# A change to a kernel

A Trainium2 kernel in raw Bass. Each change is traced through the code before it is run; then its result is given, and at the end why.

## The inputs

From the reference program:

~~~python
kernel_name = 'mk_perceiver_d2_seqx_r4_8c0ce6'
~~~

The reference program's inputs, by name, type and shape:

~~~text
x: float32 [2, 256, 256]
ctx_1024: float32 [2, 4096, 256]
mask_1x1xSxS2_ik1: int32 [1, 1, 256, 4096]
L0_xattn_wq: float32 [256, 256]
L0_xattn_wk: float32 [256, 256]
L0_xattn_wv: float32 [256, 256]
L0_xattn_wo: float32 [256, 256]
L0_xattn_rel_bias: float32 [32, 16]
L0_attn_W_in: float32 [256, 1024]
L0_attn_conv_w: float32 [512, 1, 4]
L0_attn_conv_b: float32 [512]
L0_attn_W_x: float32 [512, 33]
L0_attn_A_log: float32 [512, 16]
L0_attn_D_param: float32 [512]
L0_attn_W_out: float32 [512, 256]
L0_ffn_W_r: float32 [256, 256]
L0_ffn_W_k: float32 [256, 256]
L0_ffn_W_v: float32 [256, 256]
L0_ffn_mu_r: float32 [256]
L0_ffn_mu_k: float32 [256]
L1_xattn_Wq: float32 [256, 256]
L1_xattn_bq: float32 [256]
L1_xattn_Wk: float32 [256, 256]
L1_xattn_bk: float32 [256]
L1_xattn_Wv: float32 [256, 256]
L1_xattn_bv: float32 [256]
L1_xattn_Wo: float32 [256, 256]
L1_xattn_bo: float32 [256]
L1_attn_time_decay: float32 [256]
L1_attn_time_first: float32 [256]
L1_attn_key_w: float32 [256, 256]
L1_attn_value_w: float32 [256, 256]
L1_attn_recep_w: float32 [256, 256]
L1_attn_out_w: float32 [256, 256]
L1_ffn_w_gate: float32 [1024, 256]
L1_ffn_w_up: float32 [1024, 256]
L1_ffn_w_down: float32 [256, 1024]
~~~

## The kernel

This version passes the check below. Parts that the changes do not touch are left out, as marked.

~~~python
from contextlib import ExitStack
import numpy as np
import concourse.bass as bass
from concourse import mybir
F32 = mybir.dt.float32
BF16 = mybir.dt.bfloat16
I32 = mybir.dt.int32
ALU = mybir.AluOpType
ACT = mybir.ActivationFunctionType
AX = mybir.AxisListType
B, T, D = 2, 256, 256
S = 4096
H, DH = 16, 16
R = B * T
RT = R // 128
KC = D // 128
CH = 512
NCH = B * S // CH
HG = 4
NG = H // HG
NT = S // 128
QT = NT // 4
VW = DH + 1
ROWS = 6 * DH
KROWS = ROWS + 3
DI = 512
DC = DI // 128
NS = 16
NB = 32
TW = 384
RW = 640
VEC = 640
FI = 1024
FC = FI // 128
MASKED = -1e20
LOWEST = -3.0e38
ROUND = 12582912.0
EPS = 1e-5
UNITS = 2 * HG * (S // CH)
STEPS = 2 * NG
UNITS_AT = (((1, 1, 1),) + ((1, 2, 2), (1, 1, 2)) * 6 + ((1, 0, 1), (1, 1, 2), (0, 0, 1)),
# ... lines 42 to 47 stand in the diff
DONE = [total(L, OWN, ROWS_AT) for L in range(2)]
def units_at(L, k, j, part):
    first = total(L, OWN if j >= OWN else 0, j) + sum(UNITS_AT[L][j][:part])
    first, k = (first, k + 2) if j >= OWN else (first + LEAD[L], k + 1)
    return [(k, first + m) for m in range(UNITS_AT[L][j][part] if k < STEPS else 0)]
def rows_before(L, k):
    return min(UNITS * (k + 1) + DONE[L], UNITS * STEPS)
def bank_turn(L, n):
    return n + max(0, n - DONE[L]) // UNITS
def unit(u):
    q, r = divmod(u, UNITS // 4)
    hh, r = divmod(r, 4)
    tt, c2 = divmod(r, 2)
    return q, hh, tt, 2 * q + c2
def build(nc, A, out):
    ctx = ExitStack()
    with ctx:
        def sb(name, shape, dt):
            return ctx.enter_context(nc.sbuf_tensor(name, shape, dt))
        sems = {}
        def sem(name):
            if name not in sems:
                sems[name] = ctx.enter_context(nc.semaphore(name))
            return sems[name]
        k_dram = [nc.dram_tensor(f"k_parts{L}", (H, 3 * DH, B * S), BF16, kind="Internal").ap() for L in range(2)]
        v_dram = [nc.dram_tensor(f"v_ones{L}", (NG, 128, B * NT * HG * VW), F32, kind="Internal").ap() for L in range(2)]
        q_dram = [nc.dram_tensor(f"q_parts{L}", (3, H * DH, R), BF16, kind="Internal").ap() for L in range(2)]
        bias_dram = nc.dram_tensor("bias_vectors", (H, 128 + 2 * VEC), F32, kind="Internal").ap()
        x = sb("x", [128, RT, D], F32)
        xn = sb("xn", [128, RT, D], F32)
        xnT = sb("xnT", [128, KC, R], F32)
        wo_pad = sb("wo_pad", [128, NG, D], F32)
        identf = sb("identf", [128, 128], F32)
        identb = sb("identb", [128, 128], BF16)
        zsel = sb("zsel", [128, HG], F32)
        onesf = sb("onesf", [128, 128], F32)
        bcself = sb("bcself", [96, 32], F32)
        bcsel = sb("bcsel", [96, 32], BF16)
        stats = sb("stats", [128, RT, 6], F32)
        mv = sb("mv", [128, RT, 2], F32)
        vare = sb("vare", [128, RT], F32)
        nhalf = sb("nhalf", [128, RT], F32)
        rstd = sb("rstd", [128, RT], F32)
        mx = sb("mx", [128, 8, 8], F32)
        mneg = sb("mneg", [128, 8], F32)
        mres = sb("mres", [128, 8], F32)
        mparts = sb("mparts", [128, 3, 8], BF16)
        zr = sb("zr", [128, 64], F32)
        cols = sb("cols", [128, 64], F32)
        fsc = sb("fsc", [128, 48], F32)
        acoef = sb("acoef", [128, DC * NS], F32)
        Kz = [sb(f"Kz{b}", [128, HG, S], BF16) for b in range(B)]
        Tz = sb("Tz", [128, H * 3 * CH], BF16)
        Vz = sb("Vz", [128, B, NT * HG * VW], F32)
        Qz = sb("Qz", [128, H * R], BF16)
        Pz = sb("Pz", [128, 8960], F32)
        OT = sb("OT", [128, NG, R], F32)
        PS = ctx.enter_context(nc.psum_tensor("PS", [128, 8, 512], F32))
        K0, K1 = (Kz[b][:, :, :].rearrange("p h s -> p (h s)").bitcast(F32) for b in range(B))
        Vf = Vz[:, :, :].rearrange("p a b -> p (a b)")
# ... lines 108 to 115 stand in the diff
            o = 2048 + 1536 * s + 256 * (3 * half + part)
            return Pz[:, o:o + 256].bitcast(BF16)
        def kres(half):
            return Pz[:, 5120 + 512 * half:5632 + 512 * half]
        def vb(s):
            return Pz[:, 6144 + 1088 * s:6144 + 1088 * s + 1088].rearrange("p (g w) -> p g w", g=NG)
        def tile3(zone, o, c, n):
            return zone[:, o:o + c * n].rearrange("p (c n) -> p c n", c=c)
        wk = [tile3(Vf, 0, KC, D), tile3(K0, 0, KC, D)]
        wv = [tile3(Vf, 512, KC, D), tile3(K0, 512, KC, D)]
        wq = [tile3(Vf, 1024, KC, D), tile3(Pz, 1536, KC, D)]
        win = tile3(K0, 1536, KC, 2 * DI)
        wx = tile3(K0, 3584, DC, 2 * NS + 1)
        wout = tile3(K0, 3716, DC, D)
        wr = tile3(Pz, 0, KC, D)
        wkey = tile3(Pz, 512, KC, D)
        wval = tile3(Pz, 1024, KC, D)
        relb = Vf[0:NB, 1600:1600 + H]
        onehot = Vf[0:NB, 1664:1664 + 2 * VEC]
        bvec = OTf[0:H, 128:128 + 2 * VEC]
        bpad = Vf[0:H, 2944:2944 + 128 + 2 * VEC]
        bias_rows = Tz[:, 4 * S:4 * S + 2 * HG * RW].bitcast(F32).rearrange("p (h n) -> p h n", n=RW)
        bias_cols = Tz[:, 4 * S + 2 * HG * RW:4 * S + 2 * HG * (RW + TW)].bitcast(F32).rearrange("p (h n) -> p h n", n=TW)
        bjunk = Pz[:, 8320:8320 + CH].bitcast(BF16).rearrange("p (a n) -> p a n", a=2)
        qf = [tile3(K1, 0, 2, R), tile3(Pz, 2048, 2, R)]
        qr = [tile3(K1, 1024, 2, R), tile3(Pz, 3072, 2, R)]
        qpart = [[tile3(z, o + 512 * a, 2, R // 2).bitcast(BF16) for a in range(3)] for z, o in ((K1, 2048), (Qf, 0))]
        bo_row = Pz[:, 8640:8896]
        maskall = Tz[:, 0:4 * S]
        masks = Tz[:, 0:2 * S].rearrange("p (t s) -> p t s", t=2)
        maskTs = Tz[:, 2 * S:4 * S].rearrange("p (i t) -> p i t", i=NT)
# ... lines 147 to 153 stand in the diff
        uu = tile3(K1, 4120, DC, R)
        dt = K1[:, 6168:6680]
        abar = [PS[:, 2 + m_ % 2, :] for m_ in range(DC)]
        dbx = [tile3(Vf, 2048, DC, R), tile3(K1, 2072, DC, R)]
        res = tile3(Qf, 0, DC, R)
        Bc = [Qf[:, 2048:2560], Qf[:, 2560:3072]]
        tmp = Qf[:, 3072:3584]
        tmp2 = Qf[:, 3584:4096]
        hc = tile3(OTf, 0, DC, R)
        bcp = Tz[0:96, 24064:24576]
        bt32 = Pz[0:32, 8320:8576].bitcast(BF16)
        yg = tile3(K1, 0, DC, R)
        xcd = hc
        ysum = [PS[:, m_, :] for m_ in range(2)] + \
            [Tz[:, 4 * S + 1024 * m_:4 * S + 1024 * m_ + 1024].bitcast(F32) for m_ in range(2)]
        xr = tile3(Vf, 0, KC, R)
        xk = tile3(Vf, 1024, KC, R)
        rg = tile3(Vf, 2048, RT, D)
        ka = tile3(Qf, 0, KC, R)
        kq = tile3(Qf, 1024, KC, R)
        gated = tile3(Qf, 2048, RT, D)
        CB, CD, CW = 0, 4, 8
        CMR, CMK, CNR, CNK = 24, 26, 28, 30
        CBQ, CBK, CBV = 32, 34, 36
        CTD, CTF, CDP = 40, 42, 44
        def col(c):
            return cols[:, c:c + 1]
        block = ctx.enter_context(nc.Block())
        chain = [0]
        def mark(i_):
            chain[0] += 1
            i_.then_inc(sem("dve_chain"), 1)
        def settle(e):
            e.wait_ge(sem("dve_chain"), chain[0])
        def link(e, i_):
# ... lines 189 to 195 left out
        def kv_store(e, L, i, s):
            c = 2 * i + s
            for half in range(2):
                e.wait_ge(sem(f"kv_lo{half}"), c + NCH * L + 2)
                for part in range(3):
                    dst = k_dram[L].rearrange("h (a d) s -> h a d s", a=3)[8 * half:8 * half + 8, part, :, bass.ds(c * CH, CH)]
                    e.dma_start(dst, kb(s, half, part)).then_inc(sem(f"kv_kstored{s}"), 16)
# ... lines 203 to 206 left out
        def kv_pe(e, L, i, s, between=None):
# ... lines 208 to 226 left out
        def kv_value_tile(s, half, st):
            t = 2 * half + st
            to = vb(s).rearrange("p g (t h w) -> p g t h w", t=4, w=VW)[:, :, t, :, 0:DH]
            return to, PS[:, 6, st * D:st * D + D].rearrange("p (g h d) -> p g h d", g=NG, d=DH)
# ... lines 231 to 237 left out
        def kv_act_values(e, L, i, s, half):
# ... lines 239 to 242 left out
            for st in range(2):
                to, of = kv_value_tile(s, half, st)
                e.activation(to, of, ACT.Identity).then_inc(sem("kv_vcopied"), 1)
# ... lines 246 to 255 left out
        def kv_dve(e, L, i, s, between=None):
            c = 2 * i + s + NCH * L
            for half in range(2):
# ... lines 259 to 271 left out
                if half == 1 and L == 0:
                    e.wait_ge(sem(f"kv_vstored{s}"), 16 * (i + NCH // 2 * L + 1))
                    e.wait_ge(sem("kv_vps"), 2 * c + 2)
                    for st in range(2):
                        to, of = kv_value_tile(s, half, st)
                        e.tensor_copy(to, of).then_inc(sem("kv_vcopied"), 1)
# ... lines 278 to 285 left out
        def kv_begin(e, L):
            for s in range(2):
                v = vb(s).rearrange("p g (t w) -> p g t w", w=VW)
                for g in range(NG):
                    e.memset(v[:, g, :, DH:VW], 1.0).then_inc(sem("kv_ones"), 1)
            e.wait_ge(sem("kv_ones"), 2 * NG * (L + 1))
        def kv_credits(e):
            for half in range(2):
                e.sem_inc(sem(f"kv_res{half}"), 1)
                e.sem_inc(sem(f"kv_lo{half}"), 1)
            e.sem_inc(sem("kv_vcopied"), 2)
            for s in range(2):
                e.sem_inc(sem(f"kv_kstored{s}"), 96)
                e.sem_inc(sem(f"kv_vstored{s}"), 16)
# ... lines 300 to 341 left out
                                         ALU.add, ALU.mult))
            settle(e)
            e.tensor_copy(qpart[L][0], qf[L]).then_inc(sem("q_part"), 1)
            e.wait_ge(sem("q_part"), 3 * L + 1)
            link(e, e.tensor_tensor(qr[L], qf[L], qpart[L][0], ALU.subtract))
            e.tensor_copy(qpart[L][1], qr[L]).then_inc(sem("q_part"), 1)
            e.wait_ge(sem("q_part"), 3 * L + 2)
            e.tensor_tensor(qpart[L][2], qr[L], qpart[L][1], ALU.subtract).then_inc(sem("q_part"), 1)
        def q_store(e, L):
            for part in range(3):
                e.wait_ge(sem("q_part"), 3 * L + part + 1)
                e.dma_start(q_dram[L][part].rearrange("(h p) r -> p h r", h=2), qpart[L][part])\
                    .then_inc(sem("q_stored"), 16)
        def q_load(e, L, g):
            e.wait_ge(sem("q_stored"), 3 * 16 * (L + 1))
            for rows, part in enumerate([0, 0, 0, 1, 1, 2]):
                to = Qz[DH * rows:DH * rows + DH, HG * R * g:HG * R * g + HG * R].rearrange("p (h r) -> p h r", h=HG)
                of = q_dram[L][part, HG * DH * g:HG * DH * g + HG * DH, :].rearrange("(h d) r -> d h r", d=DH)
                e.dma_start(to, of).then_inc(sem(f"q_loaded{g}"), 16)
        UBANK = (4, 5, 7)
        def at_group(g, scale, more=0):
            return g[0] * scale + (g[1] * scale + more)
        def at_step(L, g, b, scale, more=0):
            return at_group(g, 2 * scale, (2 * NG * L + b) * scale + more)
        def at_load_keys(e, L, g, b, q):
            w = S // 4
            for rows in (3 * DH, 2 * DH, DH):
                r0 = {3: 0, 2: 3, 1: 5}[rows // DH] * DH
                src = k_dram[L][bass.ds(at_group(g, HG), HG), 0:rows, b * S + q * w:b * S + q * w + w]
                e.dma_start(Kz[b][r0:r0 + rows, :, q * w:q * w + w], src.rearrange("h r s -> r h s"))\
                    .then_inc(sem(f"at_k{b}{q}"), 16)
        def at_load_values(e, L, g, b, q):
            w = QT * HG * VW
            o = b * NT * HG * VW + q * w
            src = v_dram[L][bass.ds(at_group(g, 1), 1), :, o:o + w].rearrange("g p w -> (g p) w")
# ... lines 377 to 383 stand in the diff
                    also(q)
        def unit_bank(L, k, u):
            return UBANK[bank_turn(L, UNITS * k + u) % 3]
        def rows_bank(L, k):
            return UBANK[(rows_before(L, k) + k) % 3]
        def at_count(L, k, scale, more=0):
            return (STEPS * L + k) * scale + more
        def at_pe_unit(e, L, k, u, bank=None):
            g, b = divmod(k, 2)
            q, hh, tt, c = unit(u)
            if u % (UNITS // 4) == 0:
                e.wait_ge(sem(f"at_k{b}{q}"), 48 * (NG * L + g + 1))
            if b == 0 and u == 0:
                e.wait_ge(sem(f"q_loaded{g}"), 6 * 16 * (L + 1))
            n = UNITS * k + u
            since = (n - DONE[L]) % UNITS if n >= UNITS + DONE[L] else UNITS
            if since == 2:
                e.wait_ge(sem("at_qrows"), at_count(L, k - 1, 2, 2))
            else:
                e.wait_ge(sem("at_seen"), at_count(L, k, UNITS, u + 1 + (since < 2)))
            o = (HG * g + hh) * R + b * T + tt * 128
            e.matmul(PS[:, unit_bank(L, k, u) if bank is None else bank, :], Qz[0:ROWS, o:o + 128],
                     Kz[b][0:ROWS, hh, c * CH:c * CH + CH], start=True, stop=True).then_inc(sem("at_unit"), 1)
        def at_pe_rows(e, L, k):
            e.wait_ge(sem("at_mparts"), at_count(L, k, 1, 1))
            e.wait_ge(sem("at_seen"), at_count(L, 0, UNITS, rows_before(L, k) + 1))
            for hh in range(HG):
                p0 = 96 - 32 * (hh // 2)
                for tt in range(2):
                    o = (hh % 2) * T + tt * 128
                    m = e.matmul(PS[p0:p0 + 3, rows_bank(L, k), o:o + 128], mparts[:, :, 2 * hh + tt], identb[:, :],
                                 start=True, stop=True)
            m.then_inc(sem("at_rows"), 1)
        def at_pe_scores(e, L, k, i):
            g, b = divmod(k, 2)
            if i == 0:
                e.wait_ge(sem("at_qrows"), at_count(L, k, 2, 2))
            e.wait_ge(sem("at_exp"), at_count(L, k, NT, i + 1))
            for hh in range(HG):
                bank = 2 * (i % 2) + hh // 2
                o = (hh % 2) * T
                if L == 1 and hh % 2 == 0 and (i % 2 or i < 2):
                    e.matmul(PS[:, bank, :].rearrange("p (h t) -> p h t", h=2), identb[:, :],
                             maskTs[:, i:i + 1, :].broadcast_to([128, 2, T]), start=True, stop=False,
                             skip_group_check=True)
                elif L == 1 and hh == 0:
                    e.wait_ge(sem("at_masked"), at_count(0, k, NT // 2 - 1, i // 2))
                q = (HG * g + hh) * R + b * T
                m = e.matmul(PS[:, bank, o:o + T], Kz[b][0:KROWS, hh, i * 128:i * 128 + 128], Qz[0:KROWS, q:q + T],
                             start=(L == 0), stop=True, skip_group_check=True)
            m.then_inc(sem("at_scores"), 1)
        def at_pe_values(e, L, k, i):
            g, b = divmod(k, 2)
            if i == 0:
                e.wait_ge(sem("at_ocopied"), at_count(L, k, 1, 2))
            if i % QT == 0:
                e.wait_ge(sem(f"at_v{b}{i // QT}"), 16 * (NG * L + g + 1))
            e.wait_ge(sem("at_exp"), at_count(L, k, NT, i + 3))
# ... lines 442 to 448 stand in the diff
            for kk, u in units_at(L, k, j, part):
                at_pe_unit(e, L, kk, u)
        def at_pe_step(e, L, k):
            for j in range(NT // 2):
                if j == ROWS_AT and k + 1 < STEPS:
                    at_pe_rows(e, L, k + 1)
                for part in range(2):
                    at_pe_units(e, L, k, j, part)
                    if j < NT // 2 - 1:
                        at_pe_scores(e, L, k, 2 * j + 2 + part)
                    elif k + 1 < STEPS:
                        at_pe_scores(e, L, k + 1, part)
# ... lines 461 to 468 stand in the diff
            ps = PS[:, unit_bank(L, k, u) if bank is None else bank, :]
            if L == 0 and b == 0 and u == 0:
                e.wait_ge(sem("bias_rows"), 16 * (g + 1))
            e.wait_ge(sem("at_unit"), at_count(L, k, UNITS, u + 1))
            to = mx[:, 2 * hh + tt, c:c + 1]
            if L == 0 and c == 0:
                o = RW - CH - 128 * (1 - tt)
                e.sem_inc(sem("at_turn"), 1)
                e.tensor_tensor_reduce(bjunk[:, u // 2 % 2, :], ps, bias_rows[:, hh, o:o + CH][:, ::-1], 1.0, LOWEST,
                                       ALU.add, ALU.max, to).then_inc(sem("at_seen"), 1)
            elif L == 0:
                e.tensor_reduce(to, ps, AX.X, ALU.max).then_inc(sem("at_seen"), 1)
            else:
                e.sem_inc(sem("at_turn"), 1)
                e.tensor_tensor_reduce(junk[:, u % 3, :], ps, masks[:, tt, c * CH:c * CH + CH], 1.0, LOWEST,
                                       ALU.add, ALU.max, to).then_inc(sem("at_seen"), 1)
        def at_dve_bias(e, k, i):
            if k % 2 == 0 and i == 0:
                e.wait_ge(sem("bias_cols"), 16 * (k // 2 + 1))
            t0 = 128 if i == 2 else 0
            o = TW // 3 * i
            e.wait_ge(sem("at_scores"), at_count(0, k, NT, i + 1))
            for half in range(2):
                ps = PS[:, 2 * (i % 2) + half, :].rearrange("p (h t) -> p h t", t=T)[:, :, t0:T]
                e.tensor_tensor(ps, ps, bias_cols[:, 2 * half:2 * half + 2, o:o + T - t0][:, :, ::-1], ALU.add)\
                    .then_inc(sem("at_biased"), 1)
        def at_dve_units(e, L, k, j, part):
            for kk, u in units_at(L, k, j, part):
                at_dve_unit(e, L, kk, u)
        def at_dve_step(e, L, k):
            for j in range(NT // 2):
                if j == OWN and k + 1 < STEPS:
                    at_dve_top(e, L, k + 1)
                for part in range(2):
                    at_dve_units(e, L, k, j, part)
                    if L == 0 and j == 0 and part == 0:
                        at_dve_bias(e, k, 2)
                    if L == 0 and j == NT // 2 - 1 and k + 1 < STEPS:
                        at_dve_bias(e, k + 1, part)
                at_dve_units(e, L, k, j, 2)
        def at_dve_top(e, L, k):
            e.wait_ge(sem("at_seen"), at_count(L, k, UNITS, UNITS + 3))
            e.tensor_reduce(mneg[:, :], mx[:, :, :], AX.X, ALU.max, negate=True).then_inc(sem("at_top"), 1)
            e.wait_ge(sem("at_top"), at_count(L, k, 4, 1))
            e.tensor_copy(mparts[:, 0, :], mneg[:, :]).then_inc(sem("at_top"), 1)
            e.wait_ge(sem("at_top"), at_count(L, k, 4, 2))
            e.tensor_tensor(mres[:, :], mneg[:, :], mparts[:, 0, :], ALU.subtract).then_inc(sem("at_top"), 1)
            e.wait_ge(sem("at_top"), at_count(L, k, 4, 3))
            e.tensor_copy(mparts[:, 1, :], mres[:, :]).then_inc(sem("at_top"), 1)
            e.wait_ge(sem("at_top"), at_count(L, k, 4, 4))
            e.tensor_tensor(mparts[:, 2, :], mres[:, :], mparts[:, 1, :], ALU.subtract)\
                .then_inc(sem("at_mparts"), 1)
        def at_act_rows(e, L, k):
            g, b = divmod(k, 2)
            e.wait_ge(sem("at_rows"), at_count(L, k, 1, 1))
            for m_ in range(2):
                p0 = 96 - 32 * m_
                o = (HG * g + 2 * m_) * R
                to = Qz[96:99, o:o + 2 * R].rearrange("p (h r) -> p h r", h=2)
                e.activation(to[:, :, b * T:b * T + T], PS[p0:p0 + 3, rows_bank(L, k), :].rearrange("p (h t) -> p h t", h=2),
# ... lines 529 to 535 stand in the diff
        def at_act_step(e, L, k):
            for i in range(NT):
                if i == NT - 2 and k + 1 < STEPS:
# ... lines 539 to 554 stand in the diff
                    e.activation(PS[:, 0:2, :].rearrange("p a (h t) -> p (a h) t", h=2),
                                 maskTs[:, i + 2:i + 3, :].broadcast_to([128, HG, T]), ACT.Identity)\
                        .then_inc(sem("at_masked"), 1)
                if i == 1 and k:
                    at_act_out(e, L, k - 1)
                if i == NT - 6 and L == 1 and k == STEPS - 1:
                    tm_act_decay(e)
# ... lines 562 to 568 stand in the diff
            return bass.AP(of.tensor, of.offset + more, [[1, 128], [128 + 2 * VEC, HG], [1, width]])
        def bias_load_rows(e, g, first=False):
            if not first:
                e.wait_ge(sem("at_seen"), at_step(0, (g[0], g[1] - 1), 1, UNITS, UNITS // 4 + 3))
            e.dma_start(bias_rows, bias_table(g, 0, RW)).then_inc(sem("bias_rows"), 16)
        def bias_load_cols(e, g, first=False):
            if not first:
                e.wait_ge(sem("at_biased"), at_step(0, (g[0], g[1] - 1), 1, 6, 6))
            e.dma_start(bias_cols, bias_table(g, 128 + VEC + 1, TW)).then_inc(sem("bias_cols"), 16)
        def at_load_all(e):
            with e.Fori(1, NG) as g:
                at_load(e, 1, (g, 0), 0)
                at_load(e, 1, (g, 0), 1)
        def at_load_all_and_masks(e):
            for g in range(1, NG):
                def masks_of(b):
                    return (lambda q: mask_load(e, 8 * (g - 1) + 4 * b + q)) if g < 3 else None
                bias_load_rows(e, (0, g))
                at_load(e, 0, (0, g), 0, masks_of(0))
                bias_load_cols(e, (0, g))
                at_load(e, 0, (0, g), 1, masks_of(1))
        def at_pe(e, L):
            if L == 1:
                for u in range(UNITS):
                    at_pe_unit(e, L, 0, u)
            for u in range(DONE[L]):
                at_pe_unit(e, L, 1, u)
            at_pe_rows(e, L, 0)
            e.wait_ge(sem("at_ones"), B * HG * (L + 1))
            for u in range(DONE[L], DONE[L] + 2):
                at_pe_unit(e, L, 1, u)
            for i in range(2):
                at_pe_scores(e, L, 0, i)
            for u in range(DONE[L] + 2, LEAD[L]):
                at_pe_unit(e, L, 1, u)
# ... lines 604 to 626 left out
        def at_act_ones(e, b, hh):
            e.activation(Kz[b][ROWS:KROWS, hh, :], onesf[ROWS:KROWS, 0:1].broadcast_to([3, S]), ACT.Identity)\
                .then_inc(sem("at_ones"), 1)
        def at_act(e, L):
            if L == 1:
                e.wait_ge(sem("rows_proj"), PROJ["ssm"] + RT)
                e.wait_ge(sem("mask_done"), 16)
                for hh in range(HG):
                    for b in range(B):
                        at_act_ones(e, b, hh)
# ... lines 637 to 640 left out
        FIN_PARTS = [(g, 0, R) for g in range(NG - 1)] + [(NG - 1, 0, T), (NG - 1, T, R)]
        FIN_ROWS = [(g, r) for g in range(NG) for r in range(RT) if (g, r) < (NG - 1, RT // 2)]
        zwide = Tz[:, 22528:22528 + 2 * R].bitcast(F32)
        def fin_pe_sums(e, L, n):
            g, lo, hi = FIN_PARTS[n]
            e.wait_ge(sem("at_ocopied"), at_count(L, 2 * g + 2 * hi // R, 1, 2))
# ... lines 647 to 658 left out
        def fin_pe_rows(e, L, g, r):
            e.wait_ge(sem("fin_o"), len(FIN_PARTS) * L + g + 1 + (g == NG - 1 and r >= RT // 2))
            m = e.matmul(PS[:, 4 + r // 2, (r % 2) * D:(r % 2) * D + D], OT[:, g, r * 128:r * 128 + 128],
                         wo_pad[:, g, :], start=(g == 0 and r % 2 == 0), stop=(g == NG - 1), skip_group_check=True)
            if g == NG - 1:
# ... lines 664 to 673 left out
        def fin_pe(e, L):
            fin_pe_sums(e, L, 4)
            fin_pe_spread(e, L, 4)
            for r in range(RT // 2, RT):
                fin_pe_rows(e, L, NG - 1, r)
# ... lines 679 to 777 left out
        def ssm_act(e):
# ... lines 779 to 792 left out
            e.activation(tmp2, tmp, ACT.Exp, scale=-1.0).then_inc(sem("ssm_abs"), 1)
# ... lines 794 to 802 left out
            def decays(n, ms):
                for m_ in ms:
                    e.wait_ge(sem("ssm_scan"), 4 * n + m_ + 1)
                    e.activation(v3(abar[m_])[:, :, 1:T], v3(dt)[:, :, 1:T], ACT.Exp,
# ... lines 807 to 823 left out
        def ssm_pool(e):
            e.memset(xin[:, :, :, 0:3], 0.0).then_inc(sem("ssm_pad"), 1)
            e.wait_ge(sem("ssm_pad"), 1)
            e.sem_inc(sem("ssm_bcopied"), 1)
            e.sem_inc(sem("ssm_bfree"), 8)
            e.sem_inc(sem("ssm_scan"), 2)
            e.sem_inc(sem("ssm_hc"), 8)
# ... lines 831 to 846 left out
        def ssm_dve(e):
            e.wait_ge(sem("ssm_pad"), 1)
            for j in range(4):
                for m_ in range(DC):
                    src = xin[:, m_, :, j:j + T]
                    to = xc[:, m_, :].rearrange("p (b t) -> p b t", b=B)
                    if j == 0:
                        e.wait_ge(sem("ssm_xr"), m_ + 1)
                        e.tensor_scalar(to, src, col(CW + 4 * m_), col(CB + m_), ALU.mult, ALU.add)\
                            .then_inc(sem("ssm_conv"), 1)
                    else:
                        e.wait_ge(sem("ssm_conv"), DC * (j - 1) + m_ + 1)
                        e.scalar_tensor_tensor(out=to, in0=src, scalar=col(CW + 4 * m_ + j), in1=to,
                                               op0=ALU.mult, op1=ALU.add).then_inc(sem("ssm_conv"), 1)
            for m_ in range(DC):
                to, done = (xcd[:, m_, :], "ssm_xcd") if m_ < 2 else (ysum[m_], f"ssm_hfree{m_}")
                e.wait_ge(sem("ssm_xc"), m_ + 1)
                e.tensor_scalar(to, xc[:, m_, :], col(CD + m_), None, ALU.mult).then_inc(sem(done), 1)
# ... lines 865 to 904 left out
        def mask_load(e, p):
            if p >= 2:
                e.wait_ge(sem("mask_done"), p - 1)
            e.dma_start(maski[p % 2], A["mask_pieces"][p]).then_inc(sem(f"mask_ld{p % 2}"), 16)
        def mask_pool(e):
            for s in range(2):
                e.wait_ge(sem(f"kv_kstored{s}"), 96 * 9)
            for p in range(16):
                e.wait_ge(sem(f"mask_ld{p % 2}"), 16 * (p // 2 + 1))
                e.tensor_scalar(maskall[:, p * 1024:p * 1024 + 1024], maski[p % 2], 0.0, MASKED,
                                ALU.is_equal, ALU.mult).then_inc(sem("mask_done"), 1)
        def mix_dve(e):
# ... lines 917 to 921 left out
            for c in range(KC):
                for j, (to, mu) in enumerate(((xr, CNR), (xk, CNK))):
                    tb = to[:, c, :].rearrange("p (b t) -> p b t", b=B)
# ... lines 925 to 947 left out
            for r in range(RT):
                for c in range(KC):
                    m = e.matmul(PS[:, (5, 7)[r // 2], (r % 2) * D:(r % 2) * D + D], xr[:, c, r * 128:r * 128 + 128],
                                 wr[:, c, :], start=(c == 0), stop=(c == KC - 1))
                m.then_inc(sem("mix_rps"), 1)
            proj_pe(e, lambda m_, r: ka[:, m_, r * 128:r * 128 + 128], wval, KC, "mix_ka", 0)
        def mix_act(e):
            for m_ in range(2):
                e.wait_ge(sem("mix_k"), m_ + 1)
                e.activation(kq[:, m_, :], PS[:, m_, :], ACT.Relu).then_inc(sem("mix_relu"), 1)
            for rr in range(RT // 2):
                e.wait_ge(sem("mix_rps"), 2 * rr + 2)
                e.activation(rg[:, 2 * rr:2 * rr + 2, :], PS[:, (5, 7)[rr], :].rearrange("p (r d) -> p r d", r=2),
                             ACT.Sigmoid).then_inc(sem("mix_r"), 1)
        wval1 = tile3(K0, 0, KC, D)
        wrec1 = tile3(K0, 512, KC, D)
        wout1 = tile3(K0, 1024, KC, D)
        AW = T + 1
        e1, e2, e1b, e2b, rden = (tile3(K0, 1536 + 512 * j, KC, T) for j in range(5))
        pp = K0[:, 4096:4096 + KC * AW].rearrange("p (c t) -> p c t", c=KC)
        bb = K0[:, 4612:4612 + KC * AW].rearrange("p (c t) -> p c t", c=KC)
        ww = tile3(K0, 5128, KC, T)
        pmx = tile3(K0, 5640, KC, T)
        zeros = K0[:, 6152:6152 + T]
        dpb = tile3(K0, 6408, KC, T)
        den = tile3(K0, 6920, KC, T)
        aa = K1[:, 0:KC * B * AW].rearrange("p (c b t) -> p c b t", c=KC, b=B)
        rs = tile3(K1, 1032, KC, R)
        d1 = tile3(K1, 2056, KC, R)
        t1 = tile3(K1, 3080, KC, R)
        t2 = tile3(K1, 4104, KC, R)
        def fb(t):
            return t.unsqueeze(1).broadcast_to([128, B, T])
        def v3(t):
            return t.rearrange("p (b t) -> p b t", b=B)
# ... lines 983 to 989 stand in the diff
                step(e.memset(bb[:, c, 0:1], 0.0))
                step(e.tensor_scalar(dpb[:, c, :], zeros, col(CDP + c), None, ALU.add))
                step(e.tensor_tensor_scan(pp[:, c, 1:AW], dpb[:, c, :], zeros, pp[:, c, 0:1], ALU.add, ALU.add))
            for k, (ct, fa, fb_) in enumerate(((CTF, e1, e2), (CTD, e1b, e2b))):
                for c in range(KC):
                    step(e.tensor_scalar(ww[:, c, :], pp[:, c, 0:T], col(ct + c), None, ALU.add))
                    step(e.tensor_tensor(pmx[:, c, :], pp[:, c, 0:T], ww[:, c, :], ALU.max))
                    step(e.tensor_tensor(fa[:, c, :], pp[:, c, 0:T], pmx[:, c, :], ALU.subtract))
                    step(e.tensor_tensor(fb_[:, c, :], ww[:, c, :], pmx[:, c, :], ALU.subtract))
            e.sem_inc(sem("tm_exponents"), 1)
            e.wait_ge(sem("tm_factors"), 4)
            for c in range(KC):
                step(e.tensor_tensor_scan(bb[:, c, 1:AW], e1b[:, c, :], e2b[:, c, :], 0.0, ALU.mult, ALU.add))
                step(e.tensor_tensor(den[:, c, :], e1[:, c, :], bb[:, c, 0:T], ALU.mult))
                step(e.tensor_tensor(den[:, c, :], den[:, c, :], e2[:, c, :], ALU.add))
                step(e.tensor_scalar(den[:, c, :], den[:, c, :], 1e-6, None, ALU.add))
                step(e.reciprocal(rden[:, c, :], den[:, c, :]))
        def tm_act_decay(e):
            e.wait_ge(sem("tm_exponents"), 1)
            for t in (e1, e2, e1b, e2b):
                f = t.rearrange("p c t -> p (c t)")
                e.activation(f, f, ACT.Exp).then_inc(sem("tm_factors"), 1)
        def tm_pe(e):
            e.wait_ge(sem("ln_T"), 10)
            e.wait_ge(sem("ld_tm"), 48)
            for w, bank, name in ((wval1, 2, "tm_v"), (wrec1, 4, "tm_r")):
                for m_ in range(2):
                    for c in range(KC):
                        m = e.matmul(PS[:, bank + m_, :], w[:, c, m_ * 128:m_ * 128 + 128], xnT[:, c, :],
                                     start=(c == 0), stop=(c == KC - 1))
                    m.then_inc(sem(name), 1)
            proj_pe(e, lambda m_, r: t1[:, m_, r * 128:r * 128 + 128], wout1, KC, "tm_w", 0)
        def tm_act(e):
            for m_ in range(2):
# ... lines 1024 to 1049 left out
        wst = [OTf[:, :], Pz[:, 4096:6144], Pz[:, 6144:8192]]
        WQ = [("w_down", downq), ("w_gate", gateq), ("w_up", upq)]
# ... lines 1052 to 1054 left out
        def wq_act(e):
            for j in range(3):
                e.wait_ge(sem(f"wq_ld{j}"), 16)
                to = WQ[j][1].rearrange("p k n -> p (k n)")
                e.activation(to, wst[j], ACT.Abs, accum_out=wsum[:, j:j + 1]).then_inc(sem("wq_sum"), 1)
        def wq_pool(e):
            for j in range(3):
                e.wait_ge(sem("wq_scale"), j + 1)
                w = wst[j]
                e.tensor_scalar(w, w, wscale[:, j:j + 1], ROUND, ALU.mult, ALU.add).then_inc(sem("wq_round"), 1)
                e.wait_ge(sem("wq_round"), 2 * j + 1)
                e.tensor_scalar(w, w, -ROUND, 1.0, ALU.add, ALU.mult).then_inc(sem("wq_round"), 1)
                e.wait_ge(sem("wq_round"), 2 * j + 2)
                e.tensor_scalar(WQ[j][1].rearrange("p k n -> p (k n)"), w, 1.0, -1.0, ALU.min, ALU.max)\
                    .then_inc(sem("wq_done"), 1)
# ... lines 1070 to 1093 left out
        def ff_dve(e):
# ... lines 1095 to 1108 left out
            e.wait_ge(sem("wq_done"), 3)
            step(e.tensor_scalar(gsc, xiv, wmean[:, 1:2], None, ALU.mult))
            step(e.tensor_scalar(usc, xiv, wmean[:, 2:3], None, ALU.mult))
            e.sem_inc(sem("ff_scales"), 1)
# ... lines 1113 to 1211 left out
                    hidden(r + 1)
        @block.sync
        def _(sp):
            sp.dma_start(x[:, :, :], A["x"]).then_inc(sem("ld_x"), 16)
            kv_load(sp, 0, 0, 0)
            kv_load(sp, 0, 0, 1)
            for i in range(NCH // 2):
                if i == 2:
                    for g in range(NG):
                        q_load(sp, 0, g)
                if i == 3:
                    sp.wait_ge(sem("bias_stored"), 16)
                    bias_load_rows(sp, (0, 0), first=True)
                if i >= 2:
                    for s in range(2):
                        sp.wait_ge(sem(f"kv_kstored{s}"), 96 * i)
                    at_load_keys(sp, 0, (0, 0), (i - 2) // 4, (i - 2) % 4)
                if i == 4:
                    bias_load_cols(sp, (0, 0), first=True)
                for s in range(2):
                    if i < NCH // 2 - 1:
                        kv_load_ahead(sp, 0, i, s)
                    kv_store(sp, 0, i, s)
                if i == 0:
                    q_store(sp, 0)
                if i == 1:
                    sp.wait_ge(sem("bias_made"), 1)
                    sp.dma_start(bias_dram, bpad).then_inc(sem("bias_stored"), 16)
            for s in range(2):
                sp.wait_ge(sem(f"kv_kstored{s}"), 96 * 9)
                sp.wait_ge(sem(f"kv_vstored{s}"), 16 * 9)
            for q in range(2):
                at_load_values(sp, 0, (0, 0), 0, q)
                at_load_keys(sp, 0, (0, 0), 1, 2 + q)
# ... lines 1246 to 1252 stand in the diff
            kv_load(sp, 1, 0, 0)
            kv_load(sp, 1, 0, 1)
            sp.wait_ge(sem("fin_proj"), RT)
            for j in range(HG):
                sp.dma_start(wo_pad[32 * j:32 * j + DH, :, :], A["wo1"][j]).then_inc(sem("ld_wo1"), 16)
            with sp.Fori(0, 7) as i:
                for s in range(2):
                    kv_load_ahead(sp, 1, i, s)
                    kv_store(sp, 1, i, s)
            for s in range(2):
                kv_store(sp, 1, 7, s)
            for s in range(2):
                sp.wait_ge(sem(f"kv_kstored{s}"), 96 * 17)
                sp.wait_ge(sem(f"kv_vstored{s}"), 16 * 17)
            for name, to in (("wkey", wkey), ("wr", wr), ("wval", wval), ("bo", bo_row)):
                sp.dma_start(to, A[name]).then_inc(sem("ld_mix"), 16)
            sp.dma_start(wq[1], A["wq1"]).then_inc(sem("ld_wq1"), 16)
            sp.wait_ge(sem("rows_proj"), PROJ["ssm"] + RT)
            sp.wait_ge(sem("mask_done"), 16)
            for q in range(4):
                at_load_keys(sp, 1, (0, 0), 0, q)
            for j in range(3):
                wq_load(sp, j)
            q_store(sp, 1)
            q_load(sp, 1, 0)
            for q in range(4):
                at_load_values(sp, 1, (0, 0), 0, q)
                at_load_keys(sp, 1, (0, 0), 1, q)
            for g in range(1, NG):
                q_load(sp, 1, g)
# ... lines 1283 to 1289 stand in the diff
                sp.wait_ge(sem("ff_y"), r + 1)
                sp.dma_start(out[r], y[:, r, :]).then_inc(sem("stored"), 16)
            sp.wait_ge(sem("stored"), 16 * RT)
        @block.gpsimd
        def _(pool):
            kv_credits(pool)
            kv_begin(pool, 0)
            at_begin(pool)
            pool.memset(nhalf[:, :], -0.5).then_inc(sem("c_pool"), 1)
            pool.memset(onesf[:, :], 1.0).then_inc(sem("c_pool"), 1)
            pool.memset(wo_pad[:, :, :], 0.0).then_inc(sem("c_pool"), 1)
            pool.wait_ge(sem("c_pool"), 3)
            ln_pool(pool, 0)
            with pool.Fori(0, NCH // 2) as i:
                for s in range(2):
# ... lines 1305 to 1310 stand in the diff
            ln_pool(pool, 2)
            ln_pool(pool, 3)
            wq_pool(pool)
            ln_pool(pool, 4)
            ln_pool(pool, 5)
        @block.scalar
        def _(act):
            act.dma_start(identf[:, :], A["ident"]).then_inc(sem("ld_ident"), 16)
            act.dma_start(wq[0], A["wq0"]).then_inc(sem("ld_wq0"), 16)
            act.dma_start(wk[0], A["wk0"]).then_inc(sem("ld_wkv0"), 16)
            act.dma_start(wv[0], A["wv0"]).then_inc(sem("ld_wkv0"), 16)
            act.dma_start(relb, A["rel_bias"]).then_inc(sem("ld_small"), 16)
            act.dma_start(onehot, A["onehot"]).then_inc(sem("ld_small"), 16)
            act.dma_start(OTf[:, 0:128], A["flip"]).then_inc(sem("ld_small"), 16)
            act.dma_start(cols[:, 0:46], A["cols"]).then_inc(sem("ld_small"), 16)
            act.dma_start(zsel[:, :], A["zsel"]).then_inc(sem("ld_small"), 16)
            act.dma_start(bcself[:, :], A["bcsel"]).then_inc(sem("ld_small"), 16)
            act.dma_start(acoef[:, :], A["alog"]).then_inc(sem("ld_small"), 16)
            act.wait_ge(sem("c_pool"), 3)
            for j in range(HG):
                act.dma_start(wo_pad[32 * j:32 * j + DH, :, :], A["wo0"][j]).then_inc(sem("ld_wo0"), 16)
            ln_act(act, 0)
            with act.Fori(0, 4) as i:
                for s in range(2):
                    kv_act(act, i, s)
            act.wait_ge(sem("q_stored"), 3 * 16)
            for i in range(4, 8):
                for s in range(2):
                    kv_act(act, i, s)
                    at_act_ones(act, s, i - 4)
            act.wait_ge(sem("ld_small"), 16 * 7)
            act.activation(acoef[:, :], acoef[:, :], ACT.Exp).then_inc(sem("c_exp"), 1)
            at_act(act, 0)
            ln_act(act, 1)
            ssm_act(act)
# ... lines 1346 to 1409 left out
        def _(pe):
# ... lines 1411 to 1442 left out
            pe.wait_ge(sem("mask_done"), 16)
# ... lines 1444 to 1457 left out
def kernel(**inputs):
# ... lines 1459 to 1467 left out
    def padded_bv(v):
        o = _np.zeros((4, 32, NG), _np.float32)
        o[:, 0:DH, :] = v.reshape(NG, HG, DH).transpose(1, 2, 0)
        return o.reshape(128, NG)
    def heads(w):
        return w.reshape(NG, HG, DH, D).transpose(1, 2, 0, 3)
# ... lines 1474 to 1483 left out
    mask_st = mask.T.reshape(NT, 128, T).transpose(1, 0, 2).reshape(128, 8, 1024)
# ... lines 1485 to 1523 left out
~~~

## The check

Each version is built for the chip and then run in the instruction-level simulator with its race detector on. The run must end, and the outputs must be finite and agree with the reference within bounds. A version can fail by a data race, a semaphore race, a deadlock, NaN or inf, wrong values, a read of memory that it has not written, or a refusal by the build. The simulator fills memory that was never written with NaN and refuses most reads of bytes that still belong to an earlier tile.

## Change 1, to the kernel above

~~~diff
--- before.py
+++ after.py
@@ -42,6 +42,8 @@
             ((1, 1, 2),) * 16)
 OWN = 13
 ROWS_AT = 14
+PROBS = 6
+RUN = 4
 def total(L, j0, j1):
     return sum(map(sum, UNITS_AT[L][j0:j1]))
 LEAD = [total(L, OWN, NT // 2) for L in range(2)]
@@ -108,8 +110,8 @@
         Qf = Qz[:, :].bitcast(F32)
         OTf = OT[:, :, :].rearrange("p g r -> p (g r)")
         junk = Pz[:, 8192:8960].bitcast(BF16).rearrange("p (a n) -> p a n", a=3)
-        def probs(i):
-            return Pz[:, 1024 * (i % 4):1024 * (i % 4) + 1024]
+        def probs(n):
+            return Pz[:, 1024 * (n % PROBS):1024 * (n % PROBS) + 1024]
         def ctxb(s):
             return Pz[:, 1024 * s:1024 * s + 1024].rearrange("p (k s) -> p k s", k=KC)
         def kb(s, half, part):
@@ -147,7 +149,7 @@
         gateq = Tz[:, 4 * S:4 * S + KC * FI].rearrange("p (k n) -> p k n", k=KC)
         upq = Tz[:, 4 * S + KC * FI:4 * S + 2 * KC * FI].rearrange("p (k n) -> p k n", k=KC)
         downq = Tz[:, 4 * S + 2 * KC * FI:4 * S + 2 * KC * FI + FC * D].rearrange("p (k n) -> p k n", k=FC)
-        maski = [Pz[:, 4096 + 1024 * s:5120 + 1024 * s].bitcast(I32) for s in range(2)]
+        maski = [Pz[:, 6144 + 1024 * s:7168 + 1024 * s].bitcast(I32) for s in range(2)]
         XW = T + 3
         xin = K1[:, 0:DC * B * XW].rearrange("p (m b t) -> p m b t", m=DC, b=B)
         xc = tile3(K1, 2072, DC, R)
@@ -377,7 +379,7 @@
             e.dma_start(Vz[:, b, q * w:q * w + w], src).then_inc(sem(f"at_v{b}{q}"), 16)
         def at_load(e, L, g, b, also=None):
             for q in range(4):
-                e.wait_ge(sem("at_pv"), at_step(L, g, b, NT, QT * (q + 1) + 4 - 2 * NT))
+                e.wait_ge(sem("at_pv"), at_step(L, g, b, NT, QT * (q + 1) + PROBS - 2 * NT))
                 at_load_keys(e, L, g, b, q)
                 at_load_values(e, L, g, b, q)
                 if also:
@@ -442,7 +444,7 @@
             for hh in range(HG):
                 o = (i * HG + hh) * VW
                 m = e.matmul(PS[32 * hh:32 * hh + VW, 6, 0:T], Vz[:, b, o:o + VW],
-                             probs(i)[:, hh * T:hh * T + T], start=(i == 0), stop=(i == NT - 1),
+                             probs(at_count(L, k, NT, i))[:, hh * T:hh * T + T], start=(i == 0), stop=(i == NT - 1),
                              skip_group_check=True)
             m.then_inc(sem("at_pv"), 1)
         def at_pe_units(e, L, k, j, part):
@@ -461,8 +463,9 @@
                 at_pe_units(e, L, k, j, 2)
                 if k == STEPS - 1:
                     fin_pe_early(e, L, j)
-                for part in range(2):
-                    at_pe_values(e, L, k, 2 * j + part)
+                if (2 * j + 2) % RUN == 0:
+                    for i in range(2 * j + 2 - RUN, 2 * j + 2):
+                        at_pe_values(e, L, k, i)
         def at_dve_unit(e, L, k, u, bank=None):
             g, b = divmod(k, 2)
             q, hh, tt, c = unit(u)
@@ -529,7 +532,7 @@
                              ACT.Identity).then_inc(sem("at_qrows"), 1)
         def at_act_out(e, L, k):
             g, b = divmod(k, 2)
-            e.wait_ge(sem("at_pv"), at_count(L, k, NT, NT + 4))
+            e.wait_ge(sem("at_pv"), at_count(L, k, NT, NT + PROBS))
             if L == 1:
                 e.wait_ge(sem("wq_done"), 1)
             e.activation(OT[:, g, b * T:b * T + T], PS[:, 6, 0:T], ACT.Identity).then_inc(sem("at_ocopied"), 1)
@@ -539,16 +542,19 @@
                     at_act_rows(e, L, k + 1)
                 e.wait_ge(sem("at_scores"), at_count(L, k, NT, i + 1))
                 e.wait_ge(sem("at_pv"), at_count(L, k, NT, i + 1))
-                if i == 2 and k == 0:
+                if L == 1 and i == 0 and k == 0:
+                    e.wait_ge(sem("wq_done"), 3)
+                if i == (2, 0)[L] and k == 0:
                     for s in range(2):
                         e.wait_ge(sem(f"kv_kstored{s}"), 96 * (NCH // 2 * (L + 1) + 1))
                         e.wait_ge(sem(f"kv_vstored{s}"), 16 * (NCH // 2 * (L + 1) + 1))
+                to = probs(at_count(L, k, NT, i))
                 if L == 0 and i < 3:
                     for half in range(2):
                         e.wait_ge(sem("at_biased"), at_count(0, k, 6, 2 * i + half + 1))
-                        m = e.activation(probs(i)[:, half * 512:half * 512 + 512], PS[:, 2 * (i % 2) + half, :], ACT.Exp)
+                        m = e.activation(to[:, half * 512:half * 512 + 512], PS[:, 2 * (i % 2) + half, :], ACT.Exp)
                 else:
-                    m = e.activation(probs(i), PS[:, 2 * (i % 2):2 * (i % 2) + 2, :].rearrange("p a n -> p (a n)"), ACT.Exp)
+                    m = e.activation(to, PS[:, 2 * (i % 2):2 * (i % 2) + 2, :].rearrange("p a n -> p (a n)"), ACT.Exp)
                 m.then_inc(sem("at_exp"), 1)
                 if L == 1 and i + 2 < NT and i % 2 == 0:
                     e.wait_ge(sem("at_exp"), at_count(L, k, NT, i + 3))
@@ -562,7 +568,7 @@
         def at_begin(e):
             e.sem_inc(sem("at_seen"), 3)
             e.sem_inc(sem("at_exp"), 2)
-            e.sem_inc(sem("at_pv"), 4)
+            e.sem_inc(sem("at_pv"), PROBS)
             e.sem_inc(sem("at_ocopied"), 2)
         def bias_table(g, more, width):
             of = bias_dram[bass.ds(at_group(g, HG), HG)]
@@ -983,7 +989,7 @@
         def tm_dve_decay(e):
             def step(i_):
                 link(e, i_)
-            e.wait_ge(sem("at_pv"), NT * (4 * NG - 1) + 4)
+            e.wait_ge(sem("at_pv"), NT * (4 * NG - 1) + PROBS)
             step(e.memset(zeros, 0.0))
             for c in range(KC):
                 step(e.memset(pp[:, c, 0:1], -10000.0))
@@ -1246,7 +1252,7 @@
             for b, q in ((0, 2), (0, 3), (1, 0), (1, 1), (1, 2), (1, 3)):
                 at_load_values(sp, 0, (0, 0), b, q)
             at_load_all_and_masks(sp)
-            sp.wait_ge(sem("at_pv"), NT * (2 * NG - 1) + 4)
+            sp.wait_ge(sem("at_pv"), NT * (2 * NG - 1) + PROBS)
             for name, to in (("wk1", wk[1]), ("wv1", wv[1]), ("win", win), ("wx", wx), ("wout", wout)):
                 sp.dma_start(to, A[name]).then_inc(sem("ld_mid"), 16)
             sp.wait_ge(sem("at_ocopied"), 2 * NG + 2)
@@ -1283,7 +1289,7 @@
             for q in range(4):
                 at_load_values(sp, 1, (0, 0), 1, q)
             at_load_all(sp)
-            sp.wait_ge(sem("at_pv"), NT * (4 * NG - 1) + 4)
+            sp.wait_ge(sem("at_pv"), NT * (4 * NG - 1) + PROBS)
             for name, to in (("tm_val", wval1), ("tm_rec", wrec1), ("tm_out", wout1)):
                 sp.dma_start(to, A[name]).then_inc(sem("ld_tm"), 16)
             for r in range(RT):
@@ -1305,6 +1311,7 @@
                     kv_pool(pool, 0, i, s)
             mask_pool(pool)
             pool.wait_ge(sem("at_ocopied"), 2 * NG + 2)
+            pool.wait_ge(sem("mask_done"), 16)
             kv_begin(pool, 1)
             ln_pool(pool, 1)
             ssm_pool(pool)
~~~

### Trace

1. The diff, hunk by hunk.
 - New constants PROBS = 6 and RUN = 4.
 - `probs(n)` now rotates over six 1024-word slots, Pz 0..6144 (before: four, 0..4096).
 - `maski` moves from Pz 4096..6144 to 6144..8192.
 - `at_load`, `at_act_out`, `tm_dve_decay` and two SP waits replace the at_pv offset 4 by PROBS, and `at_begin` credits PROBS.
 - PE values index `probs` by the global tile number and are issued in runs of four.
 - ACT gains a `wq_done` 3 wait at L=1, k=0, i=0, moves the layer-1 kv wait to i=0, and writes the global slot.
 - Pool gains a `mask_done` 16 wait before `kv_begin(pool, 1)`.

2. Credits. NT = 32, NG = 4, STEPS = 8. at_pv starts at 6 and rises by one per tile. Exp n waits `at_pv` ≥ n+1, hence n−5 tiles finished, tiles 0..n−6. Slot n%6 was last read by tile n−6. For n = 0..5 the credit alone passes; n = 6 needs tile 0. Layer 1 begins at n = 256, and 256 % 6 = 4, so 32 not being a multiple of 6 matters. Writer and reader both use `at_count(L, k, NT, i)`, so both sides agree across step and layer boundaries. Every other waiter on at_pv carries the same offset: `at_act_out` needs 32(k+1) tiles; `at_load` for (g,b) needs 8(q+1) tiles of step (g−1,b); the SP waits need 7 steps of layer 0 and 15 overall, and `tm_dve_decay` needs 15 overall. No printed at_pv wait keeps the 4.

3. Does delaying PV into runs of four deadlock PE against ACT? Scores i wait for `at_exp` ≥ i+1 with credit 2, so exp i−2 must be done. At j=0 scores 2,3 need exps 0,1. At j=1 scores 4,5 need exps 2,3, then PV 0..3 run. At j=2 scores 6,7 need exps 4,5, which need no PV. At j=3 scores 8,9 need exps 6,7, which need PV 0,1, issued at j=1. In the middle, j=2m+1 needs exps 4m+2 and 4m+3, hence PV 4m−4 and 4m−3, while 4m−1 was already issued. At j=15 the next step's scores 0,1 need exps 30,31, hence PV 24,25, issued at j=13; then PV 28..31 follow. The next step's exp 0 needs local tile 26 and exp 1 tile 27, both issued; exp 2 needs tile 28, issued at j=15. No cycle there.

4. Step boundary. PV i=0 of step k waits for `at_ocopied` of step k−1, which ACT does at i=1 after all 32 PVs of step k−1. PE has issued those at the end of j=15. `at_act_rows(k+1)` at i=30 needs rows issued at j=14, reached after PV 24..27 at j=13, whose exps precede i=30. Accumulation order 0..31 with start at 0 and stop at 31 is unchanged, all in bank 6 on one engine.

5. Key loads against later units. Units of step k+2 begin at j=13 of step k. LEAD is 7 units for L0 and 12 for L1, below the quarter of 16, so only q=0 is needed, whose load waits for PV 7 of step k, issued at j=3. Quarters 1 to 3 are first used in step k+1, after all 32 PVs of step k were issued. The wait stays reachable. The tiles released also lie behind the scores that read those keys, since scores 0..7 precede PV 7 in the PE stream, and MATMULs complete in program order by the Trainium skill's TensorE page.

6. Who else holds Pz 4096..6144 in layer 0? kb(1) reaches 5120 and kres covers 5120..6144. The kstored/vstored wait at i=2 comes before slot 2 (word 2048) and therefore before slots 4 and 5. Slots 0 and 1 cover ctxb, read by kv matmuls that precede the scores on PE. The old maski bytes have moved out. ctxb for layer 1 is loaded after `at_ocopied` 10, that is, after the eighth output copy, which waits for the last PV; later kb and kres writes follow that load.

7. maski at 6144..8192 against vb (6144..8320). SP waits for `kv_vstored` 16*9 on both slots before any mask load, so layer-0 stores have read vb. junk begins at 8192 and bjunk at 8320: no overlap. Can layer-1 vb writes meet the last mask reads? The skill's GPSIMD page says consecutive Pool instructions do not synchronise the cores; the new `pool.wait_ge(sem("mask_done"), 16)` makes all 16 reads complete before `kv_begin(pool, 1)`. ACT's layer-1 value copies are called in left-out lines; the printed stream puts `ln_act(act, 1)` and `ssm_act(act)` after attention, and their Pool counterparts follow the new wait. `ssm_dve` waits on Pool's `ssm_pad`. This access closes only through those lines, though the printed order favours it.

8. Layer 1: slots 4 and 5 equal wst[1] exactly (4096..6144), and the first tile, n=256, lands in slot 4. The `wq_done` 3 wait at i=0 covers Pool's last in-place pass and read of all three weights, and also ACT's earlier reads. Slot 0 (n=258) and slot 1 (n=259) cover wr, wkey, wval and wq1; mix and the q projection are behind q_loaded, which the scores transitively require. qf[1] and qr[1], words 2048..4096, are consumed before q_part reaches its last value, hence before q_store's last DMA. The kv waits moved to i=0 guard kb and kres.

9. Does the new wq wait hang? Pool runs `wq_pool` after `ln_pool` 3 and before ln 4; `tm_pe` waits for ln_T 10, so ln 4 belongs to the later time mix and ln 3 precedes attention 1. SP issues `wq_load` before `q_store` 1, hence before any score. `wq_act` does all three sums in one call, and the older wait for wq_done 1 already forced that call before step 1's output. The DVE scale code is left out; if it scaled j=1,2 only after attention, a hang would follow, but no printed line shows that. At i=26 of the last step, `tm_act_decay` needs only 15 finished steps of PV, unaffected by the longer run.

10. Weighing. Slot arithmetic, credits and the PE/ACT cycle all close with numbers. The riskiest new access is the first layer-1 write into slot 4 over wst[1], closed by `e.wait_ge(sem("wq_done"), 3)`; next is vb over maski, closed by Pool's mask_done wait. The residue is a possible hang or race through unprinted lines. The forecast is that the version passes.

Verdict before the run: it passes the check (chance of passing: 85 in 100).

### Result

The version passed the check. It also gave the right result on a Trainium2 chip.

## Why change 1 passed

A near version failed with a data race:

~~~text
RaceCondition: Single-core race (core 0)
WRITE(Pz) without proper synchronization with prior op READ(Pz) which is Pool instruction #196, but this WRITE is only synchronized with Pool instructions through #190.
Prior Instruction I-1479 :  PL TensorScalarPtr wait:S[wq_round]>=4 out=[dt.bfloat16@Tz_set+16384:[[24576, 128], [1, 2048]]] in=[dt.float32@Pz_set+4096:[[8960, 128], [1, 2048]], 1, -1] op0=AluOpType.min reverse0=False op1=AluOpType.max reverse1=False apply_transpose=False is_tensor_scalar_addr=False is_scalar_tensor_tensor=False is_tensor_tensor_scan=False negate_second_output=False  update:S[wq_done]++1
[cut]
~~~

From that version to this one:

~~~diff
--- before.py
+++ after.py
@@ -543,7 +543,7 @@
                 e.wait_ge(sem("at_scores"), at_count(L, k, NT, i + 1))
                 e.wait_ge(sem("at_pv"), at_count(L, k, NT, i + 1))
-                if i == 4 and k == 0 and L == 1:
+                if L == 1 and i == 0 and k == 0:
                     e.wait_ge(sem("wq_done"), 3)
-                if i == 2 and k == 0:
+                if i == (2, 0)[L] and k == 0:
                     for s in range(2):
                         e.wait_ge(sem(f"kv_kstored{s}"), 96 * (NCH // 2 * (L + 1) + 1))
~~~

The slots of `probs` now turn on the global tile number, and layer 1 starts at n = 256. Since 256 % 6 = 4, its first exp writes Pz 4096..5120 and its second 5120..6144: together exactly `wst[1]`, `Pz[:, 4096:6144]`. Pool's `wq_pool` rounds that buffer in place and last reads it in the `tensor_scalar` with `ALU.min, ALU.max` that increments `wq_done`. ACT must therefore see the second `wq_done` increment (j = 1) before tile 0 of layer 1; the wait for 3 under `if L == 1 and i == 0 and k == 0:` covers it.

The near version waited at `i == 4`, the place that would fit a slot chosen by the local tile number. Its message names the prior op: Pool's read of Pz+4096, length 2048, with min and max, after `S[wq_round]>=4`, which is j = 1. The unordered writer is cut from the message; it is likely the exp of layer 1's tile 0 into slot 4.

The same hunk moves the kv wait to i = 0 in layer 1, because slots 4 and 5 also cover part of `kb(1)` and `kres`. The message does not show that wait to be needed (not run separately). The rule, that a write must be ordered after an earlier read of the same bytes, comes from the message.

The trace in hindsight. Step 8 decided it: n = 256 lands in slot 4, the first half of `wst[1]`, and the wait at i = 0 covers it.



Steps 7 and 9 rested on left-out lines: the layer-1 value copies and the DVE scale code. The run settles both doubts in the simulator, and the right result on the chip shows no hang there.

To carry over. When a buffer rotation changes from a local to a global index with a count that does not divide the loop length, recompute which slot the first tile of each later phase takes, and check that the waits for that slot's former users stand before that tile.
